# A change to a kernel

A Trainium2 kernel in raw Bass. Each change is traced through the code before it is run; then its result is given, and at the end why.

## The inputs

From the reference program:

~~~python
kernel_name = 'mk_adaln_d2_jaxref_r8_69e230'
~~~

The reference program's inputs, by name, type and shape:

~~~text
L0_attn_x: float32 [1, 2048, 128]
L0_attn_norm_w: float32 [128]
L0_attn_in_proj_w: float32 [512, 128]
L0_attn_conv_w: float32 [256, 1, 4]
L0_attn_conv_b: float32 [256]
L0_attn_x_proj_w: float32 [96, 256]
L0_attn_dt_proj_w: float32 [256, 64]
L0_attn_dt_proj_b: float32 [256]
L0_attn_A_log: float32 [256, 16]
L0_attn_D: float32 [256]
L0_attn_out_proj_w: float32 [128, 256]
L0_ffn_n1_w: float32 [128]
L0_ffn_n2_w: float32 [128]
L0_ffn_wq: float32 [128, 128]
L0_ffn_wk: float32 [128, 128]
L0_ffn_wv: float32 [128, 128]
L0_ffn_wo: float32 [128, 128]
L0_ffn_qn_w: float32 [8]
L0_ffn_kn_w: float32 [8]
L0_ffn_gate_w: float32 [4, 128]
L0_ffn_e0_up: float32 [256, 128]
L0_ffn_e0_down: float32 [128, 256]
L0_ffn_e1_w1: float32 [256, 128]
L0_ffn_e1_w2: float32 [256, 128]
L0_ffn_e1_down: float32 [128, 256]
L0_ffn_e2_l1: float32 [256, 128]
L0_ffn_e2_l2: float32 [256, 256]
L0_ffn_e2_l3: float32 [256, 256]
L0_ffn_e2_l4: float32 [128, 256]
L0_ffn_e3_down: float32 [128, 128]
L0_ffn_e3_up: float32 [256, 128]
L0_ffn_e3_out: float32 [128, 256]
L0_c: float32 [1, 128]
L0_wmod: float32 [128, 768]
L1_attn_encoder_query: float32 [8, 128, 16]
L1_attn_encoder_value: float32 [8, 128, 16]
L1_attn_mn_w1: float32 [128, 64]
L1_attn_mn_b1: float32 [64]
L1_attn_mn_w2: float32 [64, 128]
L1_attn_mn_b2: float32 [128]
L1_attn_base_metric: float32 [8, 16]
L1_attn_decoder: float32 [128, 128]
L1_attn_hebbian_U: float32 [8, 16, 4]
L1_attn_hebbian_V: float32 [8, 4, 16]
L1_ffn_w_gate: float32 [352, 128]
L1_ffn_w_up: float32 [352, 128]
L1_ffn_w_down: float32 [128, 352]
L1_c: float32 [1, 128]
L1_wmod: float32 [128, 768]
~~~

## The kernel

This version passes the check below. Parts that the changes do not touch are left out, as marked.

~~~python
from contextlib import ExitStack
import numpy as np
import concourse.bass as bass
from concourse import mybir
F32 = mybir.dt.float32
BF16 = mybir.dt.bfloat16
I32 = mybir.dt.int32
ALU = mybir.AluOpType
ACT = mybir.ActivationFunctionType
AX = mybir.AxisListType
P = 128
T = 2048
C = 128
NT = T // P
NCH = 4
CH = T // NCH
DI = 256
NST = 16
NCONV = 4
DTR = 64
XD = DTR + 2 * NST
TC = CH
HEADS = 16
HD = C // HEADS
GH = 4
NG = HEADS // GH
MZ = 32
# ... lines 28 to 39 left out
BQ = 32
# ... lines 41 to 51 left out
def weight_columns():
    packs = [
        [("c0", 1), ("c1", 1), ("wmod0", 768), ("wmod1", 768), ("ident", P), ("norm_w", 1)],
        [("in_proj", 2 * DI), ("conv_w", 8), ("conv_b", 2), ("x_proj", 2 * XD), ("dt_proj", DI),
# ... lines 56 to 80 left out
def adaln_layers_kernel(nc, x_dram, pack_dram, out_dram):
    cols, widths = weight_columns()
    ctx = ExitStack()
    with ctx:
# ... lines 85 to 87 left out
        def sem(name):
            if name not in sems:
                sems[name] = ctx.enter_context(nc.semaphore(name))
            return sems[name]
        ps = ctx.enter_context(nc.psum_tensor("ps", [P, 8 * 512], F32))
        def bank(n, width=512, at=0):
            return ps[:, n * 512 + at:n * 512 + at + width]
        packs = [sb(f"pack{n}", [P, w]) for n, w in enumerate(widths)]
        def w(name, lo=0, hi=None, rows=P):
            n, at, width = cols[name]
            return packs[n][0:rows, at + lo:at + (width if hi is None else hi)]
# ... lines 99 to 133 left out
        shift_dram = nc.dram_tensor("shift_dram", (3, HEADS, T), BF16).ap()
        ones_dram = nc.dram_tensor("ones_dram", (3, NH1, TP), BF16).ap()
        block = ctx.enter_context(nc.Block())
        A = Arena()
        xs = A.take([2, T + NCONV - 1])
# ... lines 139 to 141 left out
        du = A.take([2, T])
# ... lines 143 to 147 left out
        bc_parts = A.take([2, T], BF16)
# ... lines 149 to 156 left out
        def layernorm_stats(v, c):
# ... lines 158 to 165 left out
            v.tensor_scalar(var[:, 4 * c:4 * c + 4], mv[:, 4 * c:4 * c + 4, 1], 1e-5, None, ALU.add)\
                .then_inc(sem("var_ready"), 1)
        def layernorm_rows(v, chain, c, out, layer=None, shift=None):
# ... lines 169 to 175 left out
            if layer is not None and shift is not None:
# ... lines 177 to 179 left out
                i = v.tensor_tensor(o, o, mod[:, layer, shift, :].unsqueeze(1).to_broadcast([P, 4, C]), ALU.add)
# ... lines 181 to 190 left out
        def rms_rows_scalar(s, tag, c, tiles=range(4)):
# ... lines 192 to 194 left out
            for t in [4 * c + j for j in tiles]:
                s.activation(hn[:, t, :], h[:, t, :], ACT.Copy, scale=rms[:, t:t + 1]).then_inc(sem("rows_ready"), 1)
# ... lines 197 to 202 left out
        def rms_pool(g, tag, c, eps):
# ... lines 204 to 206 left out
            g.tensor_scalar(ms[:, rows], ms[:, rows], 1.0 / C, eps, ALU.mult, ALU.add).then_inc(sem("ms_ready"), 1)
# ... lines 208 to 215 left out
        def turn_scalar(s, tag, c, scale, bias=None, pad=0, at=None):
            s.wait_ge(sem("turned"), turn_count(tag, c))
            dst = hT[:, pad + c * CH:pad + (c + 1) * CH]
            b = bank(c if at is None else at)
            if bias is None:
                i = s.activation(dst, b, ACT.Copy, scale=scale)
            else:
                i = s.activation(dst, b, ACT.Identity, scale=scale, bias=bias)
            i.then_inc(sem("cols_ready"), 1)
        def turn_vector(v, tag, c, scale, at):
            v.wait_ge(sem("turned"), turn_count(tag, c))
            v.tensor_scalar(hT[:, c * CH:(c + 1) * CH], bank(at), scale, None, ALU.mult).then_inc(sem("cols_ready"), 1)
        def squares_vector(v, tag, c):
            n = NCH * ROOTS.index(tag) + c + 1
            v.wait_ge(sem("h_rows_ready"), n)
            for t in range(4 * c, 4 * c + 4):
                v.scalar_tensor_tensor(hn[:, t, :], h[:, t, :], 1.0, h[:, t, :], ALU.mult, ALU.mult,
                                       accum_out=ms[:, t:t + 1]).then_inc(sem("squares_ready"), 1)
        def rms_rows_vector(v, tag, c):
            n = NCH * ROOTS.index(tag) + c + 1
            v.wait_ge(sem("squares_ready"), 4 * n)
            v.wait_ge(sem("rms_ready"), n)
            for t in range(4 * c, 4 * c + 4):
                v.tensor_scalar(hn[:, t, :], h[:, t, :], rms[:, t:t + 1], None, ALU.mult).then_inc(sem("rows_ready"), 1)
        def turn_tensor(pe, tag, c, at=None):
            if tag == "o":
                pe.wait_ge(sem("attended"), NG * (c + 1))
            else:
                pe.wait_ge(sem("rows_ready"), NT * ROWS[tag] + 4 * (c + 1))
            for j in range(4):
                i = pe.transpose(bank(c if at is None else at, P, j * P), hn[:, 4 * c + j, :], ident)
            i.then_inc(sem("turned"), 1)
        ITS = NCH * NST
        B_BANK, C_BANK, DECAY_BANK, SUM_BANK, OUT_BANK = 0, 1, 3, 5, 7
        GATE_AT, X_AT, RSTD_AT, NORM_AT, SCALE_AT, SHIFT_AT = 0, 2, 4, 5, 7, 8
        SQUARES_AT, RMS_AT, ROWS_AT, TURN_AT, COLS_AT = 9, 11, 12, 13, 15
        ZEROS = 3 * HEADS * T // P // 2
        ONES = 3 * NH1 * TP // P // 2
        PAIR_OF_ONES = float(np.frombuffer(np.uint32(0x3F803F80).tobytes(), np.float32)[0])
        MOD_BANK = (0, 6)
        MOD_COLS = 400
        def modulation_vector(v, chain, l):
            v.wait_ge(sem("mod_rows_ready"), l + 1)
            if l == 1:
                v.wait_ge(sem("mod_cols_ready"), 1)
            for part in range(2):
                chain(v.tensor_copy(mod[:, l, 3 * part:3 * part + 3, :].rearrange("p a b -> p (a b)"),
                                    bank(MOD_BANK[l] + part, 384)))
            if l == 1:
                chain(v.tensor_copy(modT[:, 0:1], bank(MOD_BANK[1], 1, MOD_COLS)))
                chain(v.tensor_scalar(modT[:, 1:2], bank(MOD_BANK[1], 1, MOD_COLS + 1), 1.0, None, ALU.add))
            v.tensor_scalar(mod[:, l, 1, :], mod[:, l, 1, :], 1.0, None, ALU.add).then_inc(sem("mod_copied"), 1)
            v.wait_ge(sem("mod_copied"), l + 1)
            chain(v.tensor_scalar(mod[:, l, 4, :], mod[:, l, 4, :], 1.0, None, ALU.add))
        def gates_vector(v, chain, l):
            sign, size = silu_b[:, 0, :], silu_b[:, 1, :]
            for n in (2, 5):
                chain(v.tensor_scalar(sign, mod[:, l, n, :], 0.0, 2.0, ALU.is_ge, ALU.mult))
                chain(v.scalar_tensor_tensor(size, mod[:, l, n, :], -1.0, mod[:, l, n, :], ALU.mult, ALU.max))
                chain(v.tensor_scalar(size, size, 0.25, None, ALU.max))
                chain(v.tensor_scalar(sign, sign, -1.0, None, ALU.add))
                v.tensor_tensor(mod[:, l, n, :], sign, size, ALU.mult).then_inc(sem("gates_made"), 1)
                v.wait_ge(sem("gates_made"), 2 * l + (n + 1) // 3)
        def mamba_vector(v, chain):
            v.memset(mhalf[:, :], -0.5).then_inc(sem("mhalf_ready"), 1)
            v.memset(delta[:, 0, 0:ZEROS], 0.0).then_inc(sem("constants_made"), 1)
            v.memset(delta[:, 1, 0:ONES], PAIR_OF_ONES).then_inc(sem("constants_made"), 1)
            v.wait_ge(sem("silu_c_ready"), 1)
            for l in range(2):
                v.tensor_copy(silu_b[:, l, :], silu_c[:, l:l + 1].to_broadcast([P, P])).then_inc(sem("silu_b_ready"), 1)
            v.tensor_copy(identb[:, :], ident)
            v.wait_ge(sem("x_loaded"), 16)
            layernorm_stats(v, 0)
            modulation_vector(v, chain, 0)
            layernorm_stats(v, 1)
            for c in range(NCH):
                if c >= 1 and c + 1 < NCH:
                    layernorm_stats(v, c + 1)
                layernorm_rows(v, chain, c, h, 0, 0)
            modulation_vector(v, chain, 1)
            gates_vector(v, chain, 0)
            v.memset(xs[:, :, 0:NCONV - 1], 0.0).then_inc(sem("xs_pad"), 1)
            v.wait_ge(sem("xs_pad"), 1)
# ... lines 299 to 321 stand in the diff
                    .then_inc(sem("bc_parts_ready"), 1)
            def absolute(c):
                tok = slice(c * CH, (c + 1) * CH)
                v.wait_ge(sem("z_ready"), 2 * c + 2)
                v.scalar_tensor_tensor(du[:, :, tok], delta[:, :, tok], -1.0, delta[:, :, tok], ALU.mult,
                                       ALU.max).then_inc(sem("abs_ready"), 1)
            for c in range(NCH - 1):
                convolve(c)
            split_bc(0)
            convolve(NCH - 1)
            for c in range(1, NCH):
                split_bc(c)
                absolute(c - 1)
            absolute(NCH - 1)
            gates_vector(v, chain, 1)
            range_vector(v, chain)
            chain(v.tensor_reduce(silu_b[:, 1, 0:HEADS], ident.rearrange("p (h d) -> p h d", d=HD), AX.X, ALU.add))
            v.tensor_copy(head_ones.rearrange("p (h d) -> p h d", d=HD),
                          silu_b[:, 1, 0:HEADS].unsqueeze(2).to_broadcast([P, HEADS, HD])).then_inc(sem("head_ones_made"), 1)
            v.memset(eps_heads[:, :], 1.1920929e-07).then_inc(sem("head_ones_made"), 1)
            for c in range(NCH):
                tok = slice(c * CH, (c + 1) * CH)
                v.wait_ge(sem("log_ready"), c + 1)
                chain(v.scalar_tensor_tensor(delta[:, :, tok], delta[:, :, tok], 0.0, du[:, :, tok], ALU.max, ALU.add))
                v.tensor_tensor(du[:, :, tok], delta[:, :, tok], u[:, :, tok], ALU.mult).then_inc(sem("delta_ready"), 1)
            for it in range(ITS):
                c, n = it // NST, it % NST
                v.wait_ge(sem("inflow_ready"), it + 1)
                if it >= 2:
                    v.wait_ge(sem("read_ready"), it - 1)
                    v.wait_ge(sem("state_kept"), min(it - 1, ITS - NST))
                for hf in range(2):
                    v.wait_ge(sem("decay_ready"), 2 * it + hf + 1)
                    if c > 0 and hf == 0:
                        v.wait_ge(sem("state_kept"), NST * (c - 1) + n + 1)
                    first = 0.0 if c == 0 else state[:, n, hf:hf + 1]
                    v.tensor_tensor_scan(states[:, it % 2, hf, :], bank(DECAY_BANK + hf),
                                         inflow[:, it % 2, hf * TC:(hf + 1) * TC], first,
                                         ALU.mult, ALU.add).then_inc(sem("states_ready"), 1)
                v.wait_ge(sem("states_ready"), 2 * it + 2)
                v.wait_ge(sem("c_ready"), it + 1)
                if it >= 2:
                    v.wait_ge(sem("read_summed"), it - 1)
                v.tensor_tensor(read[:, it % 2, :].rearrange("p (a t) -> p a t", a=2), states[:, it % 2, :, :],
                                bank(C_BANK + it % 2).unsqueeze(1).to_broadcast([P, 2, TC]),
                                ALU.mult).then_inc(sem("read_ready"), 1)
                if c > 0:
                    finish_vector(v, chain, c - 1, n)
        def finish_vector(v, chain, c, n):
            tok = slice(c * CH, (c + 1) * CH)
            rows = slice(4 * c, 4 * c + 4)
            if n == GATE_AT:
                v.wait_ge(sem("read_summed"), NST * (c + 1))
                for hf in range(2):
                    v.tensor_tensor(gate_s[:, hf, tok], bank(SUM_BANK + hf), gate_s[:, hf, tok],
                                    ALU.mult).then_inc(sem("gated_ready"), 1)
            if n == X_AT:
                v.wait_ge(sem("mamba_out_ready"), c + 1)
                po = bank(OUT_BANK).rearrange("p (t c) -> p t c", c=C)
                v.wait_ge(sem("x_gated"), c + 1)
                chain(v.tensor_tensor(x[:, rows, :], po, x[:, rows, :], ALU.add))
                layernorm_stats(v, c)
            if n == NORM_AT:
                layernorm_rows(v, chain, c, h, 0, 3 if c == NCH - 1 else None)
        def mamba_scalar(s, chain):
            s.wait_ge(sem("pack0_loaded"), 16)
            s.activation(silu_c[:, :], w("c0", 0, 2), ACT.Silu).then_inc(sem("silu_c_ready"), 1)
            for k in range(3):
                idc = w("ident", 32 * k, 32 * k + 32)[32 * k:32 * k + 32, :]
                s.activation(bc_sel[32 * k:32 * k + 32, :, :], idc.unsqueeze(2).to_broadcast([32, 32, P]), ACT.Copy)\
                    .then_inc(sem("bc_sel_ready"), 1)
            s.wait_ge(sem("pack1_loaded"), 16)
            for hf in range(2):
                s.activation(d_diag[:, hf, :], ident, ACT.Copy, scale=w("D", hf, hf + 1)).then_inc(sem("bc_sel_ready"), 1)
            s.wait_ge(sem("constants_stored"), 32)
            for c in range(NCH + 1):
                if c < NCH:
                    squares_scalar(s, "a", c)
                if c > 0:
                    rms_rows_scalar(s, "a", c - 1)
                    turn_scalar(s, "a", c - 1, w("norm_w"), at=(c - 1) % 2)
                if c > 1:
                    inproj_scalar(s, c - 2)
            inner_scalar(s, 0)
            inproj_scalar(s, NCH - 1)
            for c in range(1, NCH + 2):
                if c < NCH:
                    inner_scalar(s, c)
                if c <= NCH:
                    low_scalar(s, c - 1)
                if c >= 2:
                    z_scalar(s, c - 2)
            s.activation(neg_a[:, :], w("A_log"), ACT.Exp).then_inc(sem("exp_a_ready"), 1)
            s.wait_ge(sem("exp_a_ready"), 1)
            chain(s.mul(neg_a[:, :], neg_a[:, :], -1.0))
            for c in range(NCH):
                tok = slice(c * CH, (c + 1) * CH)
                s.wait_ge(sem("abs_ready"), c + 1)
                s.activation(du[:, :, tok], du[:, :, tok], ACT.Exp, scale=-1.0).then_inc(sem("exp_ready"), 1)
            for c in range(NCH):
                tok = slice(c * CH, (c + 1) * CH)
                s.wait_ge(sem("exp_ready"), c + 1)
                s.activation(du[:, :, tok], du[:, :, tok], ACT.Ln, bias=1.0).then_inc(sem("log_ready"), 1)
            def copy_b(it):
                s.wait_ge(sem("b_ready"), it + 1)
                if it >= 2:
                    s.wait_ge(sem("inflow_ready"), it - 1)
                s.activation(b_wide[:, it % 2, :], bank(B_BANK), ACT.Copy).then_inc(sem("b_wide_ready"), 1)
            s.wait_ge(sem("pack2_loaded"), 16)
            s.wait_ge(sem("delta_ready"), 1)
            copy_b(0)
            copy_b(1)
            for it in range(ITS):
                c, n = it // NST, it % NST
                tok = slice(c * TC, (c + 1) * TC)
                if n == 0:
                    s.wait_ge(sem("delta_ready"), c + 1)
                for hf in range(2):
                    if it >= 1:
                        s.wait_ge(sem("states_ready"), 2 * (it - 1) + hf + 1)
                    s.activation(bank(DECAY_BANK + hf), delta[:, hf, tok], ACT.Exp,
                                 scale=neg_a[:, NST * hf + n:NST * hf + n + 1]).then_inc(sem("decay_ready"), 1)
                if 0 < it <= ITS - NST:
                    keep_state(s, it - 1)
                if it + 2 < ITS:
                    copy_b(it + 2)
                if c > 0:
                    finish_scalar(s, c - 1, n)
                if c == NCH - 1:
                    part_scalar(s, n)
                if c >= 2:
                    prepare_scalar(s, c - 2, n)
        def keep_state(s, it):
            s.wait_ge(sem("states_ready"), 2 * it + 2)
            s.activation(state[:, it % NST, :], states[:, it % 2, :, TC - 1], ACT.Copy)\
                .then_inc(sem("state_kept"), 1)
        def finish_scalar(s, c, n):
            for half in range(2):
                if n == SQUARES_AT + half:
                    squares_scalar(s, "b", c, range(2 * half, 2 * half + 2))
                if n == ROWS_AT + half:
                    rms_rows_scalar(s, "b", c, range(2 * half, 2 * half + 2))
            if n == COLS_AT:
                turn_scalar(s, "b", c, w("n1"), at=OUT_BANK)
# ... lines 466 to 472 stand in the diff
            return 2 + (4 * c + m) % 6
        def inproj_scalar(s, c):
            if c == 0:
                s.wait_ge(sem("xs_pad"), 1)
            for m in range(4):
# ... lines 478 to 483 stand in the diff
                        .then_inc(sem("gate_ready"), 1)
# ... lines 485 to 490 stand in the diff
            for hf in range(2):
                s.wait_ge(sem("dt_ready"), 2 * c + hf + 1)
                s.activation(delta[:, hf, tok], bank(2 + hf), ACT.Identity, bias=w("dt_b", hf, hf + 1))\
                    .then_inc(sem("z_ready"), 1)
        def mamba_tensor(pe):
            pe.wait_ge(sem("pack0_loaded"), 16)
            for l in range(2):
                pe.wait_ge(sem("silu_b_ready"), l + 1)
                for part in range(2):
                    i = pe.matmul(bank(MOD_BANK[l] + part, 384), silu_b[:, l, :],
                                  w(f"wmod{l}", 384 * part, 384 * part + 384),
                                  start=True, stop=True)
                i.then_inc(sem("mod_rows_ready"), 1)
            for n in range(2):
                i = pe.matmul(bank(MOD_BANK[1], 1, MOD_COLS + n), w("wmod1", C * n, C * n + C), silu_c[:, 1:2],
                              start=True, stop=True)
            i.then_inc(sem("mod_cols_ready"), 1)
            pe.wait_ge(sem("pack1_loaded"), 16)
            pe.wait_ge(sem("mod_copied"), 1)
            def project(c):
                pe.wait_ge(sem("u_ready"), 2 * c + 2)
                if c >= 2:
                    pe.wait_ge(sem("dt_low_ready"), c - 1)
                    pe.wait_ge(sem("bc_parts_ready"), c - 1)
                for hf in range(2):
                    i = pe.matmul(bank(c % 2)[0:XD, :], w("x_proj", XD * hf, XD * hf + XD), u[:, hf, c * CH:(c + 1) * CH],
                                  start=hf == 0, stop=hf == 1)
                i.then_inc(sem("xdbl_ready"), 1)
            def into(c):
                cols_ready(pe, "a", c + 1)
                for m in range(4):
                    k = 4 * c + m
                    if k == 4:
                        pe.wait_ge(sem("mod_copied"), 2)
                    if k >= 6:
                        last_c, last_m = (k - 6) // 4, (k - 6) % 4
                        if last_m < 2:
                            pe.wait_ge(sem(f"xs_ready{last_m}"), last_c + 1)
                        else:
                            pe.wait_ge(sem("gate_ready"), 2 * last_c + last_m - 1)
                    pe.matmul(bank(inproj_bank(c, m)), w("in_proj", P * m, P * m + P), hT[:, c * CH:(c + 1) * CH],
                              start=True, stop=True).then_inc(sem("inproj_ready"), 1)
            def turn(c):
                if c >= 2:
                    cols_ready(pe, "a", c - 1)
                turn_tensor(pe, "a", c, at=c % 2)
            def step_size(c):
                pe.wait_ge(sem("dt_low_ready"), c + 1)
                for hf in range(2):
                    if c == 0:
                        pe.wait_ge(sem("gate_ready"), 2 * NCH)
                        pe.wait_ge(sem("xs_ready1"), NCH)
                    else:
                        pe.wait_ge(sem("z_ready"), 2 * (c - 1) + hf + 1)
                    pe.matmul(bank(2 + hf), w("dt_proj", P * hf, P * hf + P, rows=DTR),
                              dt_low[0:DTR, c * CH:(c + 1) * CH], start=True, stop=True).then_inc(sem("dt_ready"), 1)
            turn(0)
            turn(1)
            into(0)
            turn(2)
            into(1)
            turn(3)
            into(2)
            cols_ready(pe, "a")
            project(0)
            into(3)
            for c in range(NCH):
                if c + 1 < NCH:
                    project(c + 1)
                step_size(c)
            pe.wait_ge(sem("z_ready"), 2 * NCH)
            pe.wait_ge(sem("bc_parts_ready"), NCH)
            pe.wait_ge(sem("bc_stacked"), 2 * NCH)
            pe.wait_ge(sem("bc_sel_ready"), 5)
            def widen(it, which):
                if it >= ITS:
                    return
                c, n = it // NST, it % NST
                if which == 0 and it >= 1:
                    pe.wait_ge(sem("b_wide_ready"), it)
                if which == 1 and it >= 2:
                    pe.wait_ge(sem("read_ready"), it - 1)
                dst = bank(B_BANK) if which == 0 else bank(C_BANK + it % 2)
                pe.matmul(dst, bc_sel[0:3 * 2 * NST, NST * which + n, :], bc_stack[0:3 * 2 * NST, c * TC:(c + 1) * TC],
                          start=True, stop=True).then_inc(sem(("b_ready", "c_ready")[which]), 1)
            def accumulate(it):
                c, n = it // NST, it % NST
                pe.wait_ge(sem("read_ready"), it + 1)
                if n == 0 and c > 0:
                    pe.wait_ge(sem("gated_ready"), 2 * c)
                if n == 0:
                    for hf in range(2):
                        pe.matmul(bank(SUM_BANK + hf), d_diag[:, hf, :], u[:, hf, c * TC:(c + 1) * TC],
                                  start=True, stop=False)
                for hf in range(2):
                    i = pe.matmul(bank(SUM_BANK + hf), ident, read[:, it % 2, hf * TC:(hf + 1) * TC],
                                  start=False, stop=n == NST - 1)
                i.then_inc(sem("read_summed"), 1)
                if c > 0:
                    finish_tensor(pe, c - 1, n)
                if c >= 2:
                    prepare_tensor(pe, c - 2, n)
            widen(0, 0)
            widen(0, 1)
            widen(1, 0)
            for it in range(ITS):
                widen(it + 1, 1)
                widen(it + 2, 0)
                if it > 0:
                    accumulate(it - 1)
            accumulate(ITS - 1)
        def finish_tensor(pe, c, n):
            if n == GATE_AT:
                pe.wait_ge(sem("gated_ready"), 2 * c + 2)
                pe.wait_ge(sem("gate_applied"), 1)
                if c > 0:
                    cols_ready(pe, "b", c)
                for t in range(4 * c, 4 * c + 4):
                    for hf in range(2):
                        i = pe.matmul(bank(OUT_BANK, P, (t % 4) * P), gate_s[:, hf, t * P:(t + 1) * P],
                                      w("out_proj", C * hf, C * hf + C), start=hf == 0, stop=hf == 1)
                i.then_inc(sem("mamba_out_ready"), 1)
            if n == TURN_AT:
                if c >= 1:
                    pe.wait_ge(sem("slot_read"), SLOTS_OF * c)
                turn_tensor(pe, "b", c, at=OUT_BANK)
        def mamba_pool(g):
            g.wait_ge(sem("mhalf_ready"), 1)
            rstd_pool(g, 0)
            rstd_pool(g, 1)
            for c in range(NCH):
                if c >= 1 and c + 1 < NCH:
                    rstd_pool(g, c + 1)
                rms_pool(g, "a", c, 1e-5)
            for c in range(NCH):
                tok = slice(c * CH, (c + 1) * CH)
                g.wait_ge(sem("bc_parts_ready"), c + 1)
                for k in range(2):
                    g.tensor_copy(bc_stack[32 * k:32 * k + 32, tok], bc_parts[DTR:XD, k, tok])\
                        .then_inc(sem("bc_stacked"), 1)
                    g.wait_ge(sem("bc_stacked"), 2 * c + k + 1)
            g.wait_ge(sem("conv_steps"), 2 * NCONV * NCH)
            for it in range(ITS):
                c, n = it // NST, it % NST
                if n == 0:
                    g.wait_ge(sem("delta_ready"), c + 1)
                g.wait_ge(sem("b_wide_ready"), it + 1)
                if it >= 2:
                    g.wait_ge(sem("states_ready"), 2 * (it - 1))
                g.tensor_tensor(inflow[:, it % 2, :].rearrange("p (a t) -> p a t", a=2), du[:, :, c * TC:(c + 1) * TC],
                                b_wide[:, it % 2, :].unsqueeze(1).to_broadcast([P, 2, TC]), ALU.mult)\
                    .then_inc(sem("inflow_ready"), 1)
                if c == 0:
                    gate_first_pool(g, n)
                else:
                    finish_pool(g, c - 1, n)
                if c == 1 and n < 2:
                    clear_pool(g, n)
                if c == NCH - 1:
                    part_pool(g, n)
            g.wait_ge(sem("gated_ready"), 2 * NCH)
            g.wait_ge(sem("read_summed"), ITS)
            for c in range(2, NCH):
                clear_pool(g, c)
            rstd_pool(g, NCH - 1)
            rms_pool(g, "b", NCH - 1, 1.1920929e-07)
        def gate_first_pool(g, n):
            gate = mod[:, 0, 2, :].unsqueeze(1)
            if n == 2:
                g.wait_ge(sem("gates_made"), 1)
                out_proj = w("out_proj").rearrange("p (a b) -> p a b", a=2)
                g.tensor_tensor(out_proj, out_proj, gate.to_broadcast([P, 2, C]), ALU.mult).then_inc(sem("gate_applied"), 1)
            if n >= 4 and n < 4 + 2 * NCH:
                c = (n - 4) // 2
                rows = slice(4 * c, 4 * c + 4)
                if n % 2 == 0:
                    g.tensor_tensor(hn[:, rows, :], h[:, rows, :], gate.to_broadcast([P, 4, C]), ALU.mult)\
                        .then_inc(sem("gate_applied"), 1)
                else:
                    g.wait_ge(sem("gate_applied"), c + 2)
                    g.tensor_tensor(x[:, rows, :], x[:, rows, :], hn[:, rows, :], ALU.add).then_inc(sem("x_gated"), 1)
        def finish_pool(g, c, n):
            o = h[:, 4 * c:4 * c + 4, :]
            if n == RSTD_AT:
                rstd_pool(g, c)
            if n == SCALE_AT:
                g.wait_ge(sem("centred"), NT + 4 * (c + 1))
                g.tensor_tensor(o, o, mod[:, 0, 4, :].unsqueeze(1).to_broadcast([P, 4, C]), ALU.mult)\
                    .then_inc(sem("gate_applied"), 1)
            if n == SHIFT_AT:
                g.wait_ge(sem("gate_applied"), NCH + 1 + c + 1)
                g.tensor_tensor(o, o, mod[:, 0, 3, :].unsqueeze(1).to_broadcast([P, 4, C]), ALU.add)\
                    .then_inc(sem("h_rows_ready"), 1)
            if n == RMS_AT:
                rms_pool(g, "b", c, 1.1920929e-07)
        def load_pack(sp, n):
            sp.dma_start(packs[n][:, :], pack_dram[n]).then_inc(sem(f"pack{n}_loaded"), 16)
        def mamba_sync(sp):
            sp.dma_start(packs[0][:, :], pack_dram[0]).then_inc(sem("pack0_loaded"), 16)
            sp.dma_start(x[:, :, :], x_dram.rearrange("(t p) c -> p t c", p=P)).then_inc(sem("x_loaded"), 16)
            for n in range(1, 3):
                load_pack(sp, n)
                if n == 1:
                    sp.wait_ge(sem("constants_made"), 2)
                    for dram, half, words in ((shift_dram, 0, ZEROS), (ones_dram, 1, ONES)):
                        sp.dma_start(dram.rearrange("s h t -> (s h t)").rearrange("(p a) -> p a", p=P),
                                     delta[:, half, 0:words].bitcast(BF16)).then_inc(sem("constants_stored"), 16)
        def words(space, at, shape, dt=F32):
            n = int(np.prod(shape)) // (2 if dt == BF16 else 1)
            a = space[:, at:at + n]
            if dt == BF16:
                a = a.bitcast(BF16)
            if len(shape) == 2:
                return a.rearrange("p (a b) -> p a b", a=shape[0])
            return a.rearrange("p (a b c) -> p a b c", a=shape[0], b=shape[1])
        trib = sb("trib", [P, P], BF16)
        eps_heads = sb("eps_heads", [P, 1])
        head_ones = silu_b[:, 0, :]
        keep = arena[:, ARENA - P:ARENA]
        B = Arena()
        B.at = 4102
        probs = B.take([4, 2, CH])
        acc_sb = B.take([2, CH])
        rden = B.take([16])
        k_stack = [words(arena, at, [SLOTS, CH], BF16) for at in (0, 2048, 12294, 14342)]
# ... lines 716 to 723 left out
        parts_dram = [nc.dram_tensor(n, (3, C, T), BF16).ap() for n in ("q_parts_dram", "k_parts_dram")]
# ... lines 725 to 740 left out
        def copy_values(engine, c):
            slot_ready(engine, c, 4)
            engine.wait_ge(sem("vp_cleared"), 2 * (c + 1))
            dst = vp[c][:, :, 0:HEADS * (HD + 1)].rearrange("p t (h d) -> p t h d", d=HD + 1)[:, :, :, 0:HD]
            return dst, bank(TURN_BANK).rearrange("p (t h d) -> p t h d", t=4, d=HD)
        def roots_scalar(s, c, last):
            r = roots[c][:, :, :].rearrange("p a b -> p (a b)")
            s.wait_ge(sem("head_ones_made"), 2)
            if last is None:
                chain_ln = s.activation(r, r, ACT.Ln, scale=1.0 / HD, bias=eps_heads[:, :])
                chain_ln.then_inc(sem("qk_logs"), 2)
            else:
                s.activation(roots[c][:, 0, :], roots[c][:, 0, :], ACT.Ln, scale=1.0 / HD, bias=eps_heads[:, :])\
                    .then_inc(sem("qk_logs"), 1)
                s.activation(roots[c][:, 1, :], last, ACT.Ln, scale=1.0 / HD, bias=eps_heads[:, :])\
                    .then_inc(sem("slot_read"), 1)
        def exps_scalar(s, c):
            r = roots[c][:, :, :].rearrange("p a b -> p (a b)")
            s.activation(r, r, ACT.Exp, scale=-0.5).then_inc(sem("qk_root"), 1)
        def prepare_scalar(s, c, n):
            b = bank(TURN_BANK)
            for side in range(2):
                if n == 5 + 4 * side:
# ... lines 764 to 767 left out
                    s.activation(heads[c][:, side, :], b, ACT.Copy, scale=w(("qn", "kn")[side])).then_inc(sem("slot_read"), 1)
            if n == 7:
                slot_ready(s, c, 1)
                s.activation(roots[c][:, 0, :], b, ACT.Copy).then_inc(sem("slot_read"), 1)
# ... lines 772 to 775 left out
            if n == 13:
                dst, src = copy_values(s, c)
                s.activation(dst, src, ACT.Copy).then_inc(sem("slot_read"), 1)
# ... lines 779 to 782 left out
        def part_scalar(s, n):
            x0 = heads[0][:, :, :]
            if n == 3:
                s.wait_ge(sem("qk_unit"), 2)
                s.activation(parts[:, :, 0, :], x0, ACT.Copy).then_inc(sem("qk_high"), 1)
            if n == 8:
                s.wait_ge(sem("qk_rest"), 2)
                s.activation(parts[:, :, 1, :], x0, ACT.Copy).then_inc(sem("qk_high"), 1)
# ... lines 791 to 823 left out
        def slot_vector(v, chain, c, slot):
            slot_ready(v, c, slot)
            side = slot // 2
            if slot == 4:
                dst, src = copy_values(v, c)
                v.tensor_copy(dst, src).then_inc(sem("slot_read"), 1)
# ... lines 830 to 876 left out
        def attend_vector(v, chain, wide):
# ... lines 878 to 893 left out
            def attended(n):
# ... lines 895 to 898 left out
                dst = hn[:, 4 * qc:4 * qc + 4, GH * HD * g:GH * HD * (g + 1)].rearrange("p t (j d) -> p t j d", d=HD)
                v.tensor_tensor(dst, bank(TURN_BANK).rearrange("p (t j d) -> p t j d", t=4, j=GH)[:, :, :, 0:HD],
# ... lines 901 to 947 left out
        def add_attended(v, c):
            v.wait_ge(sem("wo_ready"), c + 1)
            dst = h[:, 4 * c:4 * c + 4, MZ:C]
            v.tensor_tensor(dst, dst, bank(TURN_BANK, 4 * MC).rearrange("p (t c) -> p t c", c=MC), ALU.add)\
# ... lines 952 to 1010 left out
        def attention_scalar(s, chain):
            s.wait_ge(sem("read_summed"), NST * (NCH - 1) + 1)
            for n, (qc, g, kt) in enumerate(units):
# ... lines 1014 to 1020 left out
                for pair in range(2):
# ... lines 1022 to 1026 left out
                    s.activation(probs[:, k % 4, :, q0:CH], b[:, :, q0:CH], ACT.Exp, scale=HD ** -0.5)\
# ... lines 1028 to 1138 left out
        def load_rows(sp, side, c, stack, name):
            tok = slice(c * CH, (c + 1) * CH)
            for n, combo in enumerate(COMBOS):
                src = parts_dram[side][combo[side]].rearrange("(s j d) t -> j d s t", j=2, d=HD)
                for j in range(2):
                    at = HB * j + HD * n
                    sp.dma_start(stack[at:at + HD, :, :], src[j][:, :, tok]).then_inc(sem(name), 16)
        def load_shifts(sp, c, name):
            src = shift_dram.rearrange("s (a j) t -> j s a t", j=2)
            for j in range(2):
                at = HB * j + KSC
                sp.dma_start(q_stack[c][at:at + 3, :, :], src[j][:, :, c * CH:(c + 1) * CH]).then_inc(sem(name), 16)
# ... lines 1151 to 1157 left out
        def attend_sync(sp, wide):
            for c in range(NCH):
                sp.wait_ge(sem("qk_parts_ready"), 2 * (c + 1))
                tok = slice(c * CH, (c + 1) * CH)
                for side in range(2):
                    sp.dma_start(parts_dram[side][:, :, tok].rearrange("s c t -> c s t"), parts[:, side, :, :])\
# ... lines 1164 to 1218 left out
        def route_choose_vector(v, chain, c):
# ... lines 1220 to 1222 left out
            chain(v.tensor_reduce(row_sum[:, rows], r, AX.X, ALU.add))
# ... lines 1224 to 1231 left out
            chain(v.tensor_tensor(be, be, ti, ALU.add))
            chain(v.tensor_reduce(e, be, AX.X, ALU.add))
            chain(v.scalar_tensor_tensor(e, e, 1.5, r, ALU.is_lt, ALU.mult))
            chain(v.tensor_reduce(row_sum[:, rows], e, AX.X, ALU.add))
            chain(v.tensor_scalar(row_sum[:, rows], row_sum[:, rows], 1e-8, None, ALU.add))
            chain(v.reciprocal(row_max[:, rows], row_sum[:, rows]))
            chain(v.tensor_tensor(e, e, per_row(row_max, rows), ALU.mult))
        def moe_vector(v, chain):
            for c in range(NCH):
# ... lines 1241 to 1246 left out
                v.scalar_tensor_tensor(o, t, 1.0, pair, ALU.add, ALU.mult).then_inc(sem("gated_steps"), 1)
# ... lines 1248 to 1257 left out
                for d, (e, _, _, _) in enumerate(downs):
# ... lines 1259 to 1262 left out
                    for j in range(4):
                        t = 4 * c + j
                        i = v.scalar_tensor_tensor(h[:, t, MZ:C], bank(6 + n % 2, MC, j * MC), expert_w[:, t, e:e + 1],
                                                   h[:, t, MZ:C], ALU.mult, ALU.add)
# ... lines 1267 to 1271 left out
                chain(v.tensor_tensor(x[:, rows, :], x[:, rows, :], h[:, rows, :], ALU.add))
# ... lines 1273 to 1275 left out
        def moe_scalar(s, chain):
            for c in range(NCH):
                for j, (_, _, out) in enumerate(steps):
# ... lines 1279 to 1286 left out
                    dst = hid[out][:, c % 2, :, :].rearrange("p a b -> p (a b)")
                    if j == 3:
                        s.activation(dst, pair, ACT.Tanh, scale=0.5).then_inc(sem("hidden_steps"), 1)
                    else:
                        s.activation(dst, pair, ACT.Gelu).then_inc(sem("hidden_steps"), 1)
# ... lines 1292 to 1311 left out
        def moe_tensor(pe):
            pe.wait_ge(sem("pack3_loaded"), 16)
            for c in range(NCH):
                tok = slice(c * CH, (c + 1) * CH)
                cols_ready(pe, "m", c + 1)
                for j, (src, weight, out) in enumerate(steps):
# ... lines 1318 to 1320 left out
                    if src is not None:
                        made = [n for n, st in enumerate(steps) if st[2] == src][0]
                        wait_hidden(pe, c, made)
                    nk = 1 if src is None else blocks_of(src)
                    nb = blocks_of(out)
                    for b in range(nb):
                        for kb in range(nk):
                            rhs = hT[:, tok] if src is None else hid[src][:, c % 2, kb, :]
# ... lines 1329 to 1385 left out
        def window_vector(v, chain):
# ... lines 1387 to 1395 left out
            for c in range(NCH):
                q = q_T[:, PAD + c * CH:PAD + (c + 1) * CH]
                v.wait_ge(sem("q_cols"), c + 1)
                v.tensor_reduce(sums[:, 0, c:c + 1], q, AX.X, ALU.add).then_inc(sem("q_summed"), 1)
                v.tensor_reduce(sums[:, 1, c:c + 1], q.rearrange("p (t k) -> p t k", k=8)[:, :, 0], AX.X, ALU.add)\
                    .then_inc(sem("q_summed"), 1)
            v.wait_ge(sem("q_summed"), 2 * NCH)
            chain(v.tensor_reduce(sig[:, 0:2], sums[:, :, :], AX.X, ALU.add))
            chain(v.tensor_scalar(sig[:, 2:3], sig[:, 0:1], 1.0 / T, None, ALU.mult))
            v.scalar_tensor_tensor(sig[:, 3:4], sig[:, 1:2], 0.5 / (T // 8), sig[:, 2:3], ALU.mult, ALU.add)\
                .then_inc(sem("sig_ready"), 1)
            v.wait_ge(sem("metric_products"), 3)
            chain(v.tensor_scalar(small[:, 0:1], bank(5, 1), w("mn_b2"), 0.1, ALU.add, ALU.mult))
            chain(v.tensor_tensor(small[:, 0:1], small[:, 0:1], w("base"), ALU.add))
# ... lines 1410 to 1412 left out
            chain(v.scalar_tensor_tensor(small[:, 3:4], small[:, 0:1], 0.0, small[:, 2:3], ALU.max, ALU.add))
# ... lines 1414 to 1424 left out
            for b in range(NBT):
# ... lines 1426 to 1473 left out
                chain(v.tensor_scalar(w_sum[:, :], w_sum[:, :], 1e-8, None, ALU.add))
# ... lines 1475 to 1480 left out
        def window_out(v, chain, b):
# ... lines 1482 to 1493 left out
            if b % 2 == 1 and 0 <= c < NCH:
                v.wait_ge(sem("decoded"), c + 1)
                rows = slice(4 * c, 4 * c + 4)
                chain(v.tensor_tensor(x[:, rows, :], bank(6 + c % 2).rearrange("p (t c) -> p t c", c=C), x[:, rows, :], ALU.add))
# ... lines 1498 to 1518 left out
        def gather(v, chain, b):
# ... lines 1520 to 1522 left out
            dst = ctx_T[:, 256 * b:256 * b + 256].rearrange("p (k q) -> p k q", q=BQ)
            src = bank(4 + b % 2).rearrange("p (k j q) -> p k j q", j=2, q=BQ)
            for j in range(2):
                v.scalar_tensor_tensor(dst, src[:, :, j, :], w("parity", j, j + 1), dst, ALU.mult, ALU.add)\
                    .then_inc(sem("contexts_used"), 1)
                v.wait_ge(sem("contexts_used"), 2 * b + j + 1)
        def window_scalar(s, chain):
# ... lines 1530 to 1548 left out
            s.activation(heb_m[:, :], bank(5, C), ACT.Copy).then_inc(sem("metric_steps"), 1)
            s.wait_ge(sem("mn_abs_ready"), 1)
            chain(s.activation(small[:, 1:2], small[:, 1:2], ACT.Exp, scale=-1.0))
# ... lines 1552 to 1554 left out
            for k in range(NH1):
                s.activation(query_norm[:, k % 4, (k // 4) * WK:(k // 4 + 1) * WK],
                             hsel_m[:, k:k + 1].to_broadcast([P, WK]), ACT.Copy).then_inc(sem("norm_weights_made"), 1)
            copy_values(range(FIRST_VALUES // 2, FIRST_VALUES))
            s.wait_ge(sem("band_ready"), 3)
            def copy_near(b):
                for g in range(4):
# ... lines 1562 to 1566 left out
                    s.activation(near[:, b % 2, tiles, :].rearrange("p a b -> p (a b)"),
                                 bank(g % 2, 4 * WK), ACT.Copy).then_inc(sem("near_copied"), 1)
                    s.activation(weight[b % 2][:, tiles, :].rearrange("p a b -> p (a b)"),
                                 bank(g % 2, 4 * WK), ACT.Relu, scale=-1.0).then_inc(sem("gaps_copied"), 1)
            def closeness(b):
# ... lines 1572 to 1574 left out
                s.activation(o, o, ACT.Exp, scale=-1.0).then_inc(sem("closeness_ready"), 1)
# ... lines 1576 to 1579 left out
            s.activation(ctx_T[:, :], ctx_T[:, :], ACT.Exp, scale=-0.5).then_inc(sem("q_norm_root"), 1)
# ... lines 1581 to 1583 left out
            for c in range(NCH):
                s.wait_ge(sem("heb_made"), c + 1)
                i = s.activation(ctx_T[:, c * CH:(c + 1) * CH], bank(4 + c), ACT.Copy)
            i.then_inc(sem("heb_ready"), 1)
            def scale_queries(b):
                s.wait_ge(sem("near_made"), 4 * (b - 1))
                for k in range(NH1):
                    s.activation(scaled[:, b % 2, k, :], q_T[:, PAD + b * BATCH:PAD + (b + 1) * BATCH], ACT.Copy,
                                 scale=hsel_2m[:, k:k + 1]).then_inc(sem("queries_scaled"), 1)
            for b in range(NBT):
                if b + 2 < NBT:
                    scale_queries(b + 2)
                for g in range(4):
# ... lines 1597 to 1600 left out
                    s.activation(w_T[0:WK, k % 2, :], bank(2 + k % 2)[0:WK, :], ACT.Copy).then_inc(sem("w_T_ready"), 1)
# ... lines 1602 to 1733 left out
        def quantise(v, chain, src, dst, t, scratch):
            nb = src.shape[1] // FB
            src3, dst3 = (a.rearrange("p (b k) -> p b k", k=FB) for a in (src, dst))
# ... lines 1737 to 1742 left out
            chain(v.tensor_scalar(t.bitcast(I32), dst.bitcast(I32), 0x7F800000, None, ALU.bitwise_and))
            chain(v.tensor_scalar(t, t, 1.0, 1.5 * 2.0 ** 22, ALU.max, ALU.mult))
            chain(v.tensor_tensor(dst, dst, t, ALU.add))
            chain(v.tensor_tensor(dst, dst, t, ALU.subtract))
# ... lines 1747 to 1759 left out
        def round_mid(v, chain, c):
# ... lines 1761 to 1764 left out
            chain(v.scalar_tensor_tensor(m, t, FINEST * GRID, m, ALU.max, ALU.add))
# ... lines 1766 to 1769 left out
        def steps_scalar(s, c):
            m = mid[:, FQ * c:FQ * (c + 1), :].rearrange("p t f -> p (t f)")
            s.wait_ge(sem("mid_passes"), MID_SCALED[c])
            s.activation(grid_step[:, c % 2, :], m, ACT.Abs, scale=GRID).then_inc(sem("steps_ready"), 1)
# ... lines 1774 to 1782 left out
        def fp4_input(v, chain, c):
            layernorm_rows(v, chain, c, h, 1, 3)
            src, dst = (a[:, 4 * c:4 * c + 4, :].rearrange("p t c -> p (t c)") for a in (h, hn))
            quantise(v, chain, src, dst, w_tmp[:, 0:4 * C], w_scratch).then_inc(sem("rows_ready"), 4)
# ... lines 1787 to 1800 left out
        def add_out(v, chain, c):
            v.wait_ge(sem("down_made"), FQ * (c + 1))
            rows = slice(4 * c, 4 * c + 4)
            v.tensor_tensor(x[:, rows, :], bank(6 + c % 2).rearrange("p (t c) -> p t c", c=C), x[:, rows, :],
                            ALU.add).then_inc(sem("x_final"), 1)
        E_BANK = 4
        def fp4_scalar(s, chain):
            for n in range(2):
                s.wait_ge(sem("w_turned"), n + 1)
                s.activation(wq_T[:, n * FI:(n + 1) * FI], bank(4 + n, FI), ACT.Copy).then_inc(sem("w_T_copied"), 1)
# ... lines 1811 to 1822 left out
        def gate_up_scalar(s, c):
            if c >= 2:
                s.wait_ge(sem("mid_passes"), MID_SCALED[c - 2])
            for t in range(FQ * c, FQ * (c + 1)):
                s.wait_ge(sem("gate_up_made"), t + 1)
                s.activation(mid[:, t, :], bank(2 * (t % 2), FI), ACT.Silu)
                s.activation(up[:, c % 2, (t % FQ) * FI:(t % FQ + 1) * FI], bank(2 * (t % 2) + 1, FI), ACT.Copy)\
                    .then_inc(sem("gate_up_copied"), 1)
        def turn_mid(s, c):
            for t in range(FQ * c, FQ * (c + 1)):
# ... lines 1833 to 1835 left out
                s.activation(mid_T[:, t % 2, :], bank(4 + t % 2, 3 * P), ACT.Copy).then_inc(sem("mid_T_ready"), 1)
# ... lines 1837 to 1926 left out
def packed(inputs):
# ... lines 1928 to 1946 left out
    put("conv_w", halves(g["L0_attn_conv_w"][:, 0, :]))
# ... lines 1948 to 2010 left out
~~~

## The check

Each version is built for the chip and then run in the instruction-level simulator with its race detector on. The run must end, and the outputs must be finite and agree with the reference within bounds. A version can fail by a data race, a semaphore race, a deadlock, NaN or inf, wrong values, a read of memory that it has not written, or a refusal by the build. The simulator fills memory that was never written with NaN and refuses most reads of bytes that still belong to an earlier tile.

## Change 1, to the kernel above

~~~diff
--- before.py
+++ after.py
@@ -299,23 +299,20 @@
             v.wait_ge(sem("pack1_loaded"), 16)
             conv = du
             def convolve(c):
-                for k in range(NCONV):
+                for k in range(NCONV - 1):
                     for hf in range(2):
                         cw = w("conv_w", NCONV * hf + k, NCONV * hf + k + 1)
                         src = xs[:, hf, c * CH + k:(c + 1) * CH + k]
                         dst = conv[:, hf, c * CH:(c + 1) * CH]
                         if k == 0:
                             v.wait_ge(sem(f"xs_ready{hf}"), c + 1)
-                            v.tensor_scalar(dst, src, cw, None, ALU.mult).then_inc(sem("conv_steps"), 1)
                         else:
-                            v.wait_ge(sem("conv_steps"), 2 * NCONV * c + 2 * (k - 1) + hf + 1)
-                            v.scalar_tensor_tensor(dst, src, cw, dst, ALU.mult, ALU.add).then_inc(sem("conv_steps"), 1)
+                            v.wait_ge(sem("conv_steps"), 2 * (NCONV - 1) * c + 2 * (k - 1) + hf + 1)
+                        v.scalar_tensor_tensor(dst, src, cw, dst, ALU.mult, ALU.add).then_inc(sem("conv_steps"), 1)
             def split_bc(c):
                 low = slice(DTR, XD)
                 tok = slice(c * CH, (c + 1) * CH)
-                v.wait_ge(sem("xdbl_ready"), c + 1)
-                i = v.tensor_copy(bc_parts[low, 0, tok], bank(c % 2)[low, :])
-                chain(i)
+                v.wait_ge(sem("dt_low_ready"), c + 1)
                 chain(v.tensor_tensor(bc_rest[low, tok], bank(c % 2)[low, :], bc_parts[low, 0, tok], ALU.subtract))
                 chain(v.tensor_copy(bc_parts[low, 1, tok], bc_rest[low, tok]))
                 v.tensor_tensor(bc_stack[low, tok], bc_rest[low, tok], bc_parts[low, 1, tok], ALU.subtract)\
@@ -466,7 +463,7 @@
         def inner_scalar(s, c):
             tok = slice(c * CH, (c + 1) * CH)
             for hf in range(2):
-                s.wait_ge(sem("conv_steps"), 2 * NCONV * c + 2 * (NCONV - 1) + hf + 1)
+                s.wait_ge(sem("conv_steps"), 2 * (NCONV - 1) * c + 2 * (NCONV - 2) + hf + 1)
                 s.activation(u[:, hf, tok], du[:, hf, tok], ACT.Silu, bias=w("conv_b", hf, hf + 1))\
                     .then_inc(sem("u_ready"), 1)
         def inproj_bank(c, m):
@@ -478,6 +475,9 @@
                 s.wait_ge(sem("inproj_ready"), 4 * c + m + 1)
                 if m < 2:
                     at = NCONV - 1 + c * CH
+                    tap = NCONV * m + NCONV - 1
+                    s.activation(du[:, m, c * CH:(c + 1) * CH], bank(inproj_bank(c, m)), ACT.Copy,
+                                 scale=w("conv_w", tap, tap + 1))
                     s.activation(xs[:, m, at:at + CH], bank(inproj_bank(c, m)), ACT.Copy).then_inc(sem(f"xs_ready{m}"), 1)
                 else:
                     s.activation(gate_s[:, m - 2, c * CH:(c + 1) * CH], bank(inproj_bank(c, m)), ACT.Silu)\
@@ -485,6 +485,7 @@
         def low_scalar(s, c):
             tok = slice(c * CH, (c + 1) * CH)
             s.wait_ge(sem("xdbl_ready"), c + 1)
+            s.activation(bc_parts[DTR:XD, 0, tok], bank(c % 2)[DTR:XD, :], ACT.Copy)
             s.activation(dt_low[0:DTR, tok], bank(c % 2)[0:DTR, :], ACT.Copy).then_inc(sem("dt_low_ready"), 1)
         def z_scalar(s, c):
             tok = slice(c * CH, (c + 1) * CH)
~~~

### Trace

1. The diff, hunk by hunk.
   - `convolve`: the loop runs over `NCONV - 1` taps, every tap becomes `scalar_tensor_tensor` accumulating into `du`, and the `conv_steps` thresholds use `2 * (NCONV - 1)`.
   - `split_bc`: the copy into `bc_parts[low, 0, tok]` and the `xdbl_ready` wait are removed. A wait on `dt_low_ready` replaces them.
   - `inner_scalar`: its `conv_steps` threshold changes.
   - `inproj_scalar`: a new Copy goes from `bank(inproj_bank(c, m))` to `du`, scaled by `conv_w` tap 3.
   - `low_scalar`: a new Copy goes from PSUM rows 64 to 95 into `bc_parts[..., 0, tok]`.

2. `conv_steps` inside `convolve`. Each c now adds 3 taps x 2 halves = 6 increments.
   - At c=0, k=1, hf=0 the wait is 0+0+0+1 = 1, which the k=0, hf=0 step raises. At k=2, hf=1 it is 2+1+1 = 4, raised by k=1, hf=1.
   - At c=2, k=1, hf=0 the wait is 12+1 = 13, and two chunks give 12, so the 13th is k=0, hf=0 of that chunk.
   - At c=3, k=2, hf=1 the wait is 18+2+1+1 = 22, the k=1, hf=1 step. The last increment makes 24.
   - All increments come from one Vector queue. Each wait is met by the step intended.

3. `inner_scalar` now waits on 6c + 4 + hf + 1. At c=0 that is 5 and 6, and at c=3 it is 23 and 24. Those are the k=2 steps of each half, the last writes of `du` for that chunk. The threshold is reachable and correct.

4. Is the moved tap the right one? The removed k=3 read `xs` from c*CH+3, and the Copy to `xs` writes at `NCONV - 1 + c * CH` = c*CH+3. The projected chunk times tap 3 is therefore the same term. The column is `NCONV * m + NCONV - 1`: 3 for m=0 and 7 for m=1, matching `NCONV * hf + k`. The sum changes only in order.

5. Is the scalar write of `du` ordered before Vector reads `dst` at k=0? It carries no increment. The next ScalarE instruction writes `xs` and raises `xs_ready{m}`, and Vector waits for c+1 of it. The Trainium skill's PSUM page states that the ScalarE queue is strict FIFO. The kernel relies on the same shape in `gate_up_scalar`, where the Silu to `mid` has no increment and the following Copy has one. PE reuses the bank only after `xs_ready`, so both reads precede that. `inproj_scalar(0)` keeps the `xs_pad` wait, which follows Vector's earlier phase; the arena neighbours of `du` are left out. The scale comes from pack 1, whose wait stands earlier in `mamba_scalar`. This closes on the printed lines.

6. `low_scalar` and `split_bc`. ScalarE reads rows 64 to 95 of `bank(c % 2)`, then rows 0 to 63, and the second instruction raises `dt_low_ready`. Vector waits for c+1 before it reads rows 64 to 95 for the subtraction, so ScalarE is finished with that quadrant for chunk c. PE's `project(c)` for c >= 2 waits on both `dt_low_ready` and `bc_parts_ready` at c-1, so chunk c-2 of that bank has been read. The Copy writes bf16 to SBUF, which is a legal operand. The Pool's `bc_stack` copies wait on `bc_parts_ready`, which follows the Vector steps.

7. Does the new `dt_low_ready` wait form a cycle?
   - Vector runs convolve 0, 1, 2, then `split_bc(0)`, which needs `low_scalar(0)`. ScalarE reaches it after `inner_scalar(0)`, `inproj_scalar(3)` and `inner_scalar(1)`, needing `conv_steps` 12, already raised.
   - `inproj_scalar(3)` needs `into(3)`, which PE issues after `project(0)`; that needs only `u_ready` 2.
   - `low_scalar(1)` needs `project(1)`, which needs `u_ready` 4. `z_scalar(0)` needs `step_size(0)`, which needs `dt_low_ready` 1 and the gates.
   - `inner_scalar(3)` needs convolve 3, which comes right after `split_bc(0)`.
   - `project(2)` needs `bc_parts_ready` 1, and `project(3)` needs 2 from `split_bc(1)`, which needs `dt_low_ready` 2. No cycle appears.

8. Who else waits on `conv_steps`? `mamba_pool` has `g.wait_ge(sem("conv_steps"), 2 * NCONV * NCH)`, placed after the `bc_stack` copies and before the loop over `ITS`. The diff does not touch it. It asks for 2 x 4 x 4 = 32. In the earlier version convolve gave 4 chunks x 8 = 32 exactly. After the change the total is 4 x 6 = 24.
   - Can another line supply 8 more? Every printed increment of `conv_steps` is the single one in `convolve`, and the old total from it met 32 exactly. `NCONV` itself stays 4, as `xs` width and `at` still use it.

9. Following the Pool. It stops at the wait with the semaphore at 24. It therefore never issues `inflow_ready`. Vector's scan loop begins with `v.wait_ge(sem("inflow_ready"), it + 1)`, so it stops at it=0. ScalarE copies B for iterations 0 and 1, issues the decays of iteration 0, then waits on `states_ready` 1, which the Vector scan would raise. PE stops in `accumulate(0)` at `read_ready` 1. No engine can free the Pool, on any schedule.

10. Could another fault be met before the hang? The accesses before that point are the ones of steps 5 and 6, ordered by `xs_ready` and `dt_low_ready`, with neither unwritten nor non-finite data seen. The remaining doubt is only an unseen increment. The forecast is a deadlock: the Pool waits for 32 on a semaphore that ends at 24, and every schedule reaches it.

Verdict before the run: it deadlocks (chance of passing: 3 in 100).

### Result

The version deadlocked.

~~~text
DeadlockException: Deadlock detected!
simulate(): machine quiescent with 44 timeline(s) still parked — deadlock:
  core 0 I-16331: parked on SemWait { wait: SyncWait { sync_type: semaphore, id: 120, ant_name: Some("conv_steps"), wait_mode: sem_ge_imm, wait_value: Some(32), wait_reg: None }, receive_overhead_ns: 8 }
  core 0 I-16677: parked on SemWait { wait: SyncWait { sync_type: semaphore, id: 146, ant_name: Some("qk_parts_ready"), wait_mode: sem_ge_imm, wait_value: Some(2), wait_reg: None }, receive_overhead_ns: 0 }
  core 0 I-317: parked on SemWait { wait: SyncWait { sync_type: semaphore, id: 132, ant_name: Some("inflow_ready"), wait_mode: sem_ge_imm, wait_value: Some(1), wait_reg: None }, receive_overhead_ns: 11 }
  core 0 I-5844: parked on SemWait { wait: SyncWait { sync_type: semaphore, id: 132, ant_name: Some("inflow_ready"), wait_mode: sem_ge_imm, wait_value: Some(1), wait_reg: None }, receive_overhead_ns: 8 }
  core 0 I-8152: parked on SemWait { wait: SyncWait { sync_type: semaphore, id: 136, ant_name: Some("read_ready"), wait_mode: sem_ge_imm, wait_value: Some(1), wait_reg: None }, receive_overhead_ns: 29 }
[cut]
~~~

## Trying a fix

Steps 8 and 9 found this fault. I-16331 parks on `conv_steps` with wait value 32, the Pool's `2 * NCONV * NCH`, while `convolve` now raises 24. The repair must ask for 24. The `inflow_ready` and `read_ready` waits for 1 follow from it; the message is cut.

~~~diff
--- before.py
+++ after.py
@@ -631,5 +631,5 @@
                         .then_inc(sem("bc_stacked"), 1)
                     g.wait_ge(sem("bc_stacked"), 2 * c + k + 1)
-            g.wait_ge(sem("conv_steps"), 2 * NCONV * NCH)
+            g.wait_ge(sem("conv_steps"), 2 * (NCONV - 1) * NCH)
             for it in range(ITS):
                 c, n = it // NST, it % NST
~~~

The Pool now waits for 24, the last increment of `convolve`, so it still starts the `inflow` loop only after every convolution step has finished. No printed wait keeps the old count. What remains: the ScalarE writes of `du` and `bc_parts` carry no increment and rely on the next ScalarE instruction, and the convolution sum has a new order. Both look sound, leaving a modest risk in left-out lines and tolerances. Chance of passing: 88 in 100.

The patched version passed the check.

The run confirms that the recounted Pool wait is reached and that the outputs agree with the reference in the simulator; the patched version was not run on a chip. The patch cures the fault, keeps the whole change and gives up no overlap. The untagged ScalarE writes of `du` and `bc_parts` passed only as part of the whole version, so that run does not prove either hunk alone.

## Why change 1 failed

The rule comes from the code: a wait above the total of all increments never ends. Before the change the Pool's `2 * NCONV * NCH` equalled that total, so the wait ended only when every step in `convolve` was done. The new threshold restores it and still means that every step in `convolve` is done. A chip would hang too (not run): the Trainium skill's page on hangs lists unsatisfiable semaphore waits as a cause.

The trace in hindsight. The forecast was right, by the real cause: step 8 decided it.

Step 9 is false in two places. "then waits on `states_ready` 1": after the decays of iteration 0, ScalarE enters `copy_b(2)` and waits on `inflow_ready` 1; `keep_state` is skipped at it=0. "PE stops in `accumulate(0)`": at it=1 PE first issues `widen(2, 1)`, whose `it - 1` wait on `read_ready` is 1, so it stops there.

Step 8 rested on left-out lines for any other increment; the message settles that the semaphore never reached the old count. Step 5 leaned on FIFO issue order for an untagged write to `du`, and on left-out arena lines. The patched version met no fault there, in the simulator only.

To carry over. When a change alters how often a semaphore is raised, recount every wait on that name on every engine, including those outside the hunks: each must ask for the new count at the point that it guards, and none for more than the new total.
